# Shorter attention softmax pipeline, with the row-max hand-off, weight-turning steps and start-up work rescheduled across engines

A Trainium2 kernel in raw Bass, reviewed for correctness before it was run.

## The reference

~~~python
import numpy as np
import jax
import jax.numpy as jnp
def _softmax(x, axis=-1):
    return jax.nn.softmax(x, axis=axis)
def _gelu(x):
    return jax.nn.gelu(x, approximate=True)
def _silu(x):
    return jax.nn.silu(x)
def _sigmoid(x):
    return jax.nn.sigmoid(x)
def _layernorm(x, axis=-1, eps=1e-05):
    m = jnp.mean(x, axis=axis, keepdims=True)
    v = jnp.var(x, axis=axis, keepdims=True)
    return (x - m) / jnp.sqrt(v + eps)
def _scatter_add(tgt, idx, src, axis=0):
    return tgt.at[idx].add(src)
def _segment_sum(src, seg, n):
    return jax.ops.segment_sum(src, seg, n)
kernel_name = 'mk_decoder_preln_d1_seqx_r4_e86fe8'
def setup_inputs(seed: int=0):
    np.random.seed(seed)
    _w = jnp.asarray
    def _rec_inputs():
        import jax
        import jax.numpy as jnp
        _rk = jax.random.key(seed)
        x = -0.0002928 + 1 * jax.random.normal(jax.random.fold_in(_rk, 1), (16, 256, 512), jnp.float32)
        _lenS = 256 - jax.random.randint(jax.random.fold_in(_rk, 7), (16,), 0, max(1, 256 // 4) + 1, jnp.int32)
        _lenS2 = 256 - jax.random.randint(jax.random.fold_in(_rk, 8), (16,), 0, max(1, 256 // 4) + 1, jnp.int32)
        fside_S2_0 = -0.00337071 + 1.01897 * jax.random.normal(jax.random.fold_in(_rk, 11), (256,), jnp.float32)
        _ctx_2048P = jax.random.normal(jax.random.fold_in(_rk, 12), (16, 16, 512), jnp.float32)
        _ctx_2048c = jax.random.dirichlet(jax.random.fold_in(_rk, 512), 0.3 * jnp.ones((16,), jnp.float32), (16, 256))
        _ctx_2048t = jnp.einsum('bsk,bkd->bsd', _ctx_2048c, _ctx_2048P)
        _ctx_2048t = _ctx_2048t * jax.lax.rsqrt(jnp.mean(jnp.square(_ctx_2048t)) + 1e-12) * 0.953939
        ctx_2048 = 0.000675642 + 1.00031 * (_ctx_2048t + 0.3 * jax.random.normal(jax.random.fold_in(_rk, 612), (16, 256, 512), jnp.float32))
        return (x, fside_S2_0, ctx_2048)
    x, fside_S2_0, ctx_2048 = _rec_inputs()
    def _L0_attn_setup():
        import jax, jax.numpy as jnp
        import numpy as np
        EMBED_DIM = 512
        NUM_HEADS = 16
        HEAD_DIM = EMBED_DIM // NUM_HEADS
        SCALE = HEAD_DIM ** (-0.5)
        NEG = -9000000000000000.0
        def _act_quant(x):
            s = 127.0 / jnp.clip(jnp.max(jnp.abs(x), axis=-1, keepdims=True), 1e-05)
            return jnp.clip(jnp.round(x * s), -128.0, 127.0) / s
        def _weight_quant(w):
            s = 1.0 / jnp.clip(jnp.mean(jnp.abs(w)), 1e-05)
            return jnp.clip(jnp.round(w * s), -1.0, 1.0) / s
        def _bitlinear(x, w):
            xq = x + jax.lax.stop_gradient(_act_quant(x) - x)
            wq = w + jax.lax.stop_gradient(_weight_quant(w) - w)
            return jnp.einsum('bnc,oc->bno', xq, wq)
        key = jax.random.key(seed)
        k1, k2, k3 = jax.random.split(key, 3)
        x = jax.random.normal(k1, (2, 512, EMBED_DIM), dtype=jnp.float32)
        w_qkv = jax.random.normal(k2, (3 * EMBED_DIM, EMBED_DIM), dtype=jnp.float32) * EMBED_DIM ** (-0.5)
        w_proj = jax.random.normal(k3, (EMBED_DIM, EMBED_DIM), dtype=jnp.float32) * EMBED_DIM ** (-0.5)
        return {'x': x, 'w_qkv': w_qkv, 'w_proj': w_proj}
    _L0_attn_all = _L0_attn_setup()
    _L0_attn_in = {k: v for k, v in _L0_attn_all.items() if k in ('w_qkv', 'w_proj')}
    del _L0_attn_all
    def _L0_xattn_setup():
        import jax, jax.numpy as jnp
        import numpy as np
        key = jax.random.key(seed)
        ks = jax.random.split(key, 5)
        B, D, L, NH = (2, 256, 512, 8)
        H = D // NH
        return {'v': jax.random.normal(ks[0], (B, D, L), jnp.float32), 'k': jax.random.normal(ks[1], (H, L), jnp.float32) * 0.1, 'bias': jax.random.normal(ks[2], (D,), jnp.float32), 'x1': jax.random.normal(ks[3], (B, D, L), jnp.float32), 'x2': jax.random.normal(ks[4], (B, D, L), jnp.float32), 'num_heads': NH}
    _L0_xattn_all = _L0_xattn_setup()
    _L0_xattn_in = {k: v for k, v in _L0_xattn_all.items() if k in ('k',)}
    del _L0_xattn_all
    def _L0_ffn_setup():
        import jax, jax.numpy as jnp
        import numpy as np
        B, S, H, I = (1, 64, 512, 1536)
        def _quantized_matmul(x, w, scale):
            wq = w.astype(jnp.float8_e4m3fn).astype(x.dtype)
            y = jnp.einsum('bsi,io->bso', x, wq)
            return y * scale
        key = jax.random.key(seed)
        ks = jax.random.split(key, 7)
        return {'x': jax.random.normal(ks[0], (B, S, H), dtype=jnp.float32), 'gate_w': jax.random.normal(ks[1], (H, I), dtype=jnp.float32) * 0.02, 'up_w': jax.random.normal(ks[2], (H, I), dtype=jnp.float32) * 0.02, 'down_w': jax.random.normal(ks[3], (I, H), dtype=jnp.float32) * 0.02, 'gate_scale': jax.random.uniform(ks[4], (I,), dtype=jnp.float32, minval=0.5, maxval=1.5), 'up_scale': jax.random.uniform(ks[5], (I,), dtype=jnp.float32, minval=0.5, maxval=1.5), 'down_scale': jax.random.uniform(ks[6], (H,), dtype=jnp.float32, minval=0.5, maxval=1.5)}
    _L0_ffn_all = _L0_ffn_setup()
    _L0_ffn_in = {k: v for k, v in _L0_ffn_all.items() if k in ('gate_w', 'up_w', 'down_w', 'gate_scale', 'up_scale', 'down_scale')}
    del _L0_ffn_all
    return {'x': x, 'fside_S2_0': fside_S2_0, 'ctx_2048': ctx_2048, 'L0_attn_w_qkv': _L0_attn_in['w_qkv'], 'L0_attn_w_proj': _L0_attn_in['w_proj'], 'L0_xattn_k': _L0_xattn_in['k'], 'L0_ffn_gate_w': _L0_ffn_in['gate_w'], 'L0_ffn_up_w': _L0_ffn_in['up_w'], 'L0_ffn_down_w': _L0_ffn_in['down_w'], 'L0_ffn_gate_scale': _L0_ffn_in['gate_scale'], 'L0_ffn_up_scale': _L0_ffn_in['up_scale'], 'L0_ffn_down_scale': _L0_ffn_in['down_scale']}
def reference(x, fside_S2_0, ctx_2048, L0_attn_w_qkv, L0_attn_w_proj, L0_xattn_k, L0_ffn_gate_w, L0_ffn_up_w, L0_ffn_down_w, L0_ffn_gate_scale, L0_ffn_up_scale, L0_ffn_down_scale):
    import jax
    import jax.numpy as jnp
    def _L0_attn_ref(x, w_qkv, w_proj):
        import jax, jax.numpy as jnp
        import numpy as np
        EMBED_DIM = 512
        NUM_HEADS = 16
        HEAD_DIM = EMBED_DIM // NUM_HEADS
        SCALE = HEAD_DIM ** (-0.5)
        NEG = -9000000000000000.0
        def _act_quant(x):
            s = 127.0 / jnp.clip(jnp.max(jnp.abs(x), axis=-1, keepdims=True), 1e-05)
            return jnp.clip(jnp.round(x * s), -128.0, 127.0) / s
        def _weight_quant(w):
            s = 1.0 / jnp.clip(jnp.mean(jnp.abs(w)), 1e-05)
            return jnp.clip(jnp.round(w * s), -1.0, 1.0) / s
        def _bitlinear(x, w):
            xq = x + jax.lax.stop_gradient(_act_quant(x) - x)
            wq = w + jax.lax.stop_gradient(_weight_quant(w) - w)
            return jnp.einsum('bnc,oc->bno', xq, wq)
        B, N, C = x.shape
        H, D = (NUM_HEADS, HEAD_DIM)
        qkv = _bitlinear(x, w_qkv).reshape(B, N, 3, H, D)
        q, k, v = (qkv[:, :, 0], qkv[:, :, 1], qkv[:, :, 2])
        attn = jnp.einsum('bnhd,bmhd->bhnm', q, k) * SCALE
        causal = jnp.tril(jnp.ones((N, N), dtype=bool))
        attn = jnp.where(causal, attn, NEG)
        attn = jax.nn.softmax(attn, axis=-1)
        out = jnp.einsum('bhnm,bmhd->bnhd', attn, v).reshape(B, N, C)
        return _bitlinear(out, w_proj)
    def _L0_xattn_ref(v, k, bias, x1, x2, num_heads):
        import jax, jax.numpy as jnp
        import numpy as np
        B, D, L = v.shape
        H = D // num_heads
        fft_size = 2 * L
        vr = v.reshape(B, H, num_heads, L)
        x1r = x1.reshape(B, H, num_heads, L)
        x2r = x2.reshape(B, H, num_heads, L)
        kv = vr[:, :, :, None, :] * x2r[:, :, None, :, :]
        k_f = jnp.fft.rfft(k.astype(jnp.float32), n=fft_size)
        y = jnp.fft.irfft(jnp.fft.rfft(kv, n=fft_size) * k_f[None, :, None, None, :], n=fft_size)[..., :L]
        skip = bias.astype(jnp.float32).reshape(H, num_heads)[None, :, :, None, None]
        y = y + kv * skip
        out = jnp.einsum('bhijl,bhil->bhjl', y, x1r)
        return out.reshape(B, D, L)
    def _L0_ffn_ref(x, gate_w, up_w, down_w, gate_scale, up_scale, down_scale):
        import jax, jax.numpy as jnp
        import numpy as np
        B, S, H, I = (1, 64, 512, 1536)
        def _quantized_matmul(x, w, scale):
            wq = w.astype(jnp.float8_e4m3fn).astype(x.dtype)
            y = jnp.einsum('bsi,io->bso', x, wq)
            return y * scale
        gate = jax.nn.silu(_quantized_matmul(x, gate_w, gate_scale))
        up = _quantized_matmul(x, up_w, up_scale)
        fuse = gate * up
        return _quantized_matmul(fuse, down_w, down_scale)
    x = x + _L0_attn_ref(_layernorm(x, axis=-1), L0_attn_w_qkv, L0_attn_w_proj)
    x = x + _L0_xattn_ref(_layernorm(x, axis=-1), L0_xattn_k, fside_S2_0, ctx_2048, ctx_2048, 8)
    x = x + _L0_ffn_ref(_layernorm(x, axis=-1), L0_ffn_gate_w, L0_ffn_up_w, L0_ffn_down_w, L0_ffn_gate_scale, L0_ffn_up_scale, L0_ffn_down_scale)
    return x
_drawn_inputs = setup_inputs
def setup_inputs(seed=0):
    import zlib
    import numpy as np
    out = dict(_drawn_inputs(seed))
    spreads = {}
    factors = {'L0_ffn_gate_w': 3.397,
     'L0_ffn_up_w': 3.31,
     'L0_ffn_down_w': 3.302,
     'L0_ffn_gate_scale': 8.0,
     'L0_ffn_up_scale': 8.0,
     'L0_ffn_down_scale': 8.0}
    for name, (base, spread) in spreads.items():
        noise = np.random.default_rng([zlib.crc32(name.encode()), seed]).standard_normal(out[name].shape)
        drawn = base * np.exp(spread * noise) if base else spread * noise
        out[name] = jnp.asarray(drawn.astype(out[name].dtype))
    for name, factor in factors.items():
        out[name] = (out[name] * factor).astype(out[name].dtype)
    return out
~~~

## The kernel before

This version passed the check below.

Parts that the change does not touch are left out, as marked.

~~~python
from contextlib import ExitStack
import concourse.bass as bass
from concourse import mybir
F32 = mybir.dt.float32
F16 = mybir.dt.float16
BF16 = mybir.dt.bfloat16
I16 = mybir.dt.int16
I32 = mybir.dt.int32
ALU = mybir.AluOpType
ACT = mybir.ActivationFunctionType
AXIS = mybir.AxisListType
P = 128
RMAX = bass.bass_isa.ReduceOp.max
EPS = 1e-5
ROUND = 1.5 * 2.0 ** 23
MASKED = -1e30
FP8_STEP = 1.5 * 2.0 ** 20
FP8_MIN_NORMAL = 2.0 ** -6
EXPONENT = 0x7F800000
class Waits:
    def __init__(self, eng):
        self.eng, self.seen = eng, {}
# ... lines 23 to 45 left out
def decoder_kernel(nc, x, skip, ctx_in, w_qkv, w_proj, k_turned, w_gate, w_up, w_down,
                   gate_scale, up_scale, down_scale, x1_dram, wq8_dram, out):
    V, S, G, T, Y = nc.vector, nc.scalar, nc.gpsimd, nc.tensor, nc.sync
    B, N, C = x.shape
    HEADS, D = 16, C // 16
    CB = C // P
    NT = N // P
    M_HEADS, M_POS = k_turned.shape[0], N // k_turned.shape[0]
    INNER = w_gate.shape[1]
    IB = INNER // P
    SCORE_SCALE = float(D) ** -0.5
    PAIRS = HEADS // 2
    HALVES = 2
    H_HEADS = HEADS // HALVES
    HP = PAIRS // HALVES
    GQ = C // P
    R = P // D
    VW = D + 1
    WB = 4
    PIECE = 768
    PIECES = 2 * CB * INNER // PIECE
    NX, NPACK, NP = 8, 3, 3
    HIGH_ON_ACT = (1, 2, 3, 4, 5, 6, 7)
    with ExitStack() as ctx:
        def sb(where, name, shape, dt):
            return where.enter_context(nc.sbuf_tensor(name, shape, dt))
        def pb(where, name, shape, dt):
            return where.enter_context(nc.psum_tensor(name, shape, dt))
        def signal(name):
            return ctx.enter_context(nc.semaphore(name))
# ... lines 76 to 87 left out
        GROUP = 4
# ... lines 89 to 137 left out
        KEPT_BACK, LN_STEPS = 2, 4
        GROUPS = M_HEADS // GROUP
        MT = B * M_POS
        L = C
        LB = L // P
        HALF = MT * M_POS // 2
        HB = B // 2
        GN = GROUP * P
# ... lines 146 to 198 left out
        cbc_pe, cbc_done, xqT_pe, xqT_done = signal("cbc_pe"), signal("cbc"), signal("xqT_pe"), signal("xqT")
        wsum_dve, wsum_act, wtot_pe, wscale_done = signal("wsum_dve"), signal("wsum_act"), signal("wtot_pe"), signal("wscale")
        tern_dve, tern_act, wtr_pe = signal("tern_dve"), signal("tern_act"), signal("wtr_pe")
        wT_act, wT_dve = signal("wT_act"), signal("wT_dve")
        tab_pe, tab_done = signal("tab_pe"), signal("tab")
        qk_pe, qk_scaled, qk_high, qk_low = signal("qk_pe"), signal("qk_scaled"), signal("qk_high"), signal("qk_low")
        first_low = signal("first_low")
        packed = signals("packed", NPACK)
        v_pe, v_high, v_low = signal("v_pe"), signal("v_high"), signal("v_low")
        s_pe, max_done = signal("s_pe"), signal("max")
        negmax_done, mT_pe, mT_high, mT_low = signal("negmax"), signal("mT_pe"), signal("mT_high"), signal("mT_low")
        st_pe, exp_done = signal("st_pe"), signal("exp")
        high_act, high_dve, low_done = signal("p_high_act"), signal("p_high_dve"), signal("p_low")
        pv_pe, pv_out = signal("pv_pe"), signal("pv_out")
        o_mult, omax_done, ostep_done, oscale_done = signal("o_mult"), signal("omax"), signal("ostep"), signal("oscale")
        o_sum, o_round, c2_done = signal("o_sum"), signal("o_round"), signal("c2")
        oqT_pe, oqT_done = signal("oqT_pe"), signal("oqT")
        proj_pe, x1_done = signal("proj_pe"), signal("x1")
        fw_in, fw_stored = signals("fw_in", 2), signal("fw_stored")
        fw_mask, fw_pow_done, fw_scaled, fw_added, fw_taken = (signal("fw_mask"), signal("fw_pow"), signal("fw_scaled"),
                                                               signal("fw_added"), signal("fw_taken"))
        m_xin, m_cin, m_tin = signals("m_xin", GROUP), signal("m_cin"), signal("m_tin")
        m_xrows = signals("m_xrows", 2)
        m_toep, m_var, m_rstd, m_shift, m_v = (signal("m_toep"), signal("m_var"), signal("m_rstd"),
                                               signal("m_shift"), signal("m_v"))
        m_split, m_turned, m_ojoin, m_xsum = signal("m_split"), signal("m_turned"), signal("m_ojoin"), signal("m_xsum")
        m_ctr, m_cT, m_vtr, m_vT = signal("m_ctr"), signal("m_cT"), signal("m_vtr"), signal("m_vT")
        m_kvk, m_g, m_ck, m_oc = signal("m_kvk"), signal("m_g"), signal("m_ck"), signal("m_oc")
        m_kv, m_kvp, m_kvs = signal("m_kv"), signal("m_kvp"), signal("m_kvs")
        m_own, m_sh, m_shc = signal("m_own"), signal("m_sh"), signal("m_shc")
        m_y, m_zm, m_z, m_o, m_x2 = signal("m_y"), signal("m_zm"), signal("m_z"), signal("m_o"), signal("m_x2")
        gate_up_in = signal("gate_up_in")
        d_in = signals("d_in", 2)
        d_pow_done, d_added, d_taken = signal("d_pow"), signal("d_added"), signal("d_taken")
        mx_done, mall_done, bound_done = signal("mx"), signal("mall"), signal("bound")
        f_var, f_rstd, f_shift, f_n, f_nh, f_nl = (signal("f_var"), signal("f_rstd"), signal("f_shift"),
                                                   signal("f_n"), signal("f_nh"), signal("f_nl"))
        f_turned = signal("f_turned")
        f_tr, f_T, f_gu, f_silu, f_fuse = signal("f_tr"), signal("f_T"), signal("f_gu"), signal("f_silu"), signal("f_fuse")
        f_fh, f_fl, f_down, f_y, f_out = signal("f_fh"), signal("f_fl"), signal("f_down"), signal("f_y"), signal("f_out")
        f_stored = signals("f_stored", 2)
        PROB = HP + 4
        EXP, HIGH, LOW, WEIGH, WEIGHED = (PROB + i for i in (1, 2, 3, 4, 5))
        FINISH = WEIGHED + PAIRS
        LOAD_AHEAD = 3
        NORM_AT, PROJECT_AT = -2 * PAIRS - 8 - LOAD_AHEAD, -PAIRS - 5
        PREFETCH_AT, PREFETCHED_AT = B * PAIRS - 2, B * PAIRS + PROB
        STEPS = range(PROJECT_AT, B * PAIRS + FINISH + 5)
        OUT_ROUND_AT, OUT_TURN_AT, OUT_COPY_AT, OUT_AT, X1_AT = (4, 5), (6, 7), (7, 8), (10, 11), (11, 12)
        NEXT_TURN_AT, NEXT_COPY_AT, NEXT_OUT_AT = (5, 6), (6, 7), 7
        def out_count(b, t):
            return 2 * b + t + 1 if b < B - 2 else 2 * (B - 2) + 2 * t + b - (B - 2) + 1
        X_ROUND_AT, X_TURN_AT, X_COPY_AT = (6, 7), (8, 9), (9, 10)
        V_AT, V_SPLIT_AT = (13, 15), (14, 16)
        FIRST_V_AT, FIRST_V_SPLIT_AT = (17, 19), (18, 20)
        V_WEIGHTS_AT, PROJ_WEIGHTS_AT, LOAD_PIECES_AT = (-1, 0), (1, 2), 3
        OUT_SCALE_AT, OUT_SIGN_AT = -1, 0
        FIRST_LOW_ON_DVE = (2, 3)
        def pair(t, lag):
            n = t - lag
            return n if 0 <= n < B * PAIRS else None
        def batches(t, begin, steps, first=0):
            for b in range(first, B):
                k = t - begin - b * PAIRS
                if 0 <= k < steps:
                    yield b, k
        def project_steps(t):
            for b, k in batches(t, PROJECT_AT, PAIRS + 13):
                if b > 0 or k >= PAIRS:
                    yield b, k
        def v_step(b, k, split):
            at = (FIRST_V_SPLIT_AT if split else FIRST_V_AT) if b == 0 else (V_SPLIT_AT if split else V_AT)
            return at.index(k) if k in at else None
        def halves(t):
            for use in range(max(0, t // HP - 2), t // HP + 1):
                k = t - (use + 1) * HP
                if 0 <= k < 4 and use < HALVES * B:
                    yield use, k
        MASK_AT, CLAMP_AT, FACTOR_AT, ADD_AT, TAKE_AT, STORE_AT = 2, 3, 4, 11, 12, 13
        WEIGHT_BOUND_AT, REDUCE_AT = (PIECES - 1) * PAIRS + CLAMP_AT + 1, (B - 1) * PAIRS + FINISH + 1
        def piece(t, at):
            n, k = divmod(t - at, PAIRS)
            return n if k == (0 if n else 4) and 0 <= n < PIECES else None
        wq8 = wq8_dram.rearrange("m n p c -> m (n p c)").rearrange("m (n p c) -> m n p c", p=P, c=PIECE)
        def high_done(n):
            b, p = divmod(n, PAIRS)
            if p in HIGH_ON_ACT:
                return high_act, b * len(HIGH_ON_ACT) + HIGH_ON_ACT.index(p) + 1
            other = [i for i in range(PAIRS) if i not in HIGH_ON_ACT]
            return high_dve, b * len(other) + other.index(p) + 1
        W_ORDER = (1, 0, 2, 3)
        def wT_by_act(i, ob):
            return i == 0 or (i >= 2 and ob % 2 == 0)
        def wT_copies(i, ob, by_act):
            done = W_ORDER[:W_ORDER.index(i)]
            return (sum(wT_by_act(j, o) == by_act for j in done for o in range(WB))
                    + sum(wT_by_act(i, o) == by_act for o in range(ob + 1)))
        def w_turned(i, ob):
# ... lines 297 to 302 left out
        def turning(t):
            for i, at in ((2, V_WEIGHTS_AT), (3, PROJ_WEIGHTS_AT)):
                if t in at:
                    yield i, range(2 * at.index(t), 2 * at.index(t) + 2)
# ... lines 307 to 340 left out
        HEAD_STEPS = 2 * LB
        GROUP_STEPS = GROUP * HEAD_STEPS
        NORM_STEPS, UNITS, UNIT_STEPS = 7, 2 * IB + 2 * GROUP, 2 * IB + 2 * GROUP + 3
        GROUP_NORM_AT = GROUP_STEPS + 2
        UNIT_AT = GROUP_NORM_AT + NORM_STEPS
        MIX_STEPS = M_HEADS * HEAD_STEPS
        ALL_STEPS = UNIT_AT + (GROUPS - 1) * GROUP_STEPS + UNIT_STEPS
        DOWN_ORDER = [(t, half) for j in range(0, GROUP, 2) for half in range(2) for t in (j, j + 1)]
        DOWN_END = [2 * IB + DOWN_ORDER.index((t, 1)) for t in range(GROUP)]
        PREPARE_STEPS = 9
        SHARED_FROM, SHARED_STEPS, SHARED_ROWS = GROUP + 1, 6, (0, 2, 1, 3)
# ... lines 352 to 359 left out
        SCALE_DOWN_AT = 20
# ... lines 361 to 365 left out
        C_TURNED_FROM, V_TURNED_FROM = 2, 5
        O_TURNED_FROM = GROUP
# ... lines 368 to 375 left out
        PLANES = [use for h in range(M_HEADS) for use, there in
# ... lines 377 to 384 left out
        DOWN_AT, DOWN_PACE = 3, 5
# ... lines 386 to 400 left out
        def tensor_program(tensor):
# ... lines 402 to 454 left out
            def row_max(n):
# ... lines 456 to 467 left out
                T.matmul(s_qk[:, 4:6, :], ident_b[:], mask_qk[:], start=False, stop=True).then_inc(s_pe, 1)
            def turn_max(use):
                bank = misc1.take(("mT", use), w, (mT_low, use + 1))
                w.wait_ge(negmax_done, use + 1)
# ... lines 472 to 474 left out
            def probabilities(n):
                b, p = divmod(n, PAIRS)
                use = n // HP
                pack, nt = packs[b % NPACK], nmT[use % 2]
                def scores(to, h, key, query, first):
# ... lines 480 to 513 left out
                w.wait_ge(o_round, NT * b + t + 1)
                bank = misc1.take(("oqT", b, t), w, (oqT_done, 2 * b + t + 1))
                for cb in range(CB):
                    made = T.transpose(bank[:, cb * P:(cb + 1) * P], o_sb[:, t, cb * P:(cb + 1) * P], ident[:])
                made.then_inc(oqT_pe, 1)
            def project_out(b, t):
                bank = misc1.take(("proj", b, t), w, (x1_done, out_count(b, t)))
                w.wait_ge(oqT_done, 2 * b + t + 1)
                wT_ready(w, 3)
                for cb in range(CB):
                    made = T.matmul(bank[:], oqT[:, cb, t * P:(t + 1) * P], wprojT[:, cb, :],
                                    start=cb == 0, stop=cb == CB - 1)
                made.then_inc(proj_pe, 1)
            def turn_c(h, banks):
                bank = banks.take(("cT", h), w, (m_cT, h + 1))
                w.wait_ge(m_cin, 16 * (h + 1))
                for lb in range(LB):
                    made = T.transpose(bank[:, lb * P:(lb + 1) * P], c_sb[:, lb * P:(lb + 1) * P], ident[:])
                made.then_inc(m_ctr, 1)
            bank = misc1.take("tab", w, (tab_done, 1))
            w.wait_ge(const_done, C_BASE)
            w.wait_ge(tables_in, 48)
            T.transpose(bank[:, 0:2 * IB], rows_s[:], ident[0:2 * IB, 0:2 * IB]).then_inc(tab_pe, 1)
            weight_total(0, 4, 0)
            for j in range(2):
                turn_xq(0, j)
            turn_weights(1)
            turn_weights(0)
            spread_c(0)
            for g2 in range(4):
                multiply_qk(0, g2)
            for j in range(2):
                turn_xq(1, j)
            spread_c(1)
            for t in STEPS:
                if (n := pair(t, WEIGH)) is not None:
                    weigh(n)
                if (n := pair(t, 0)) is not None:
                    row_max(n)
                if (n := pair(t, PROB)) is not None:
                    probabilities(n)
                for b, k in batches(t, FINISH, 14):
                    if b < B - 2:
                        if k in OUT_TURN_AT:
                            turn_oq(b, OUT_TURN_AT.index(k))
                        if k in OUT_AT:
                            project_out(b, OUT_AT.index(k))
                    elif b == B - 2:
                        if k in NEXT_TURN_AT:
                            turn_oq(b, NEXT_TURN_AT.index(k))
                        if k == NEXT_OUT_AT:
                            project_out(b, 0)
                    elif k == 0:
                        turn_oq(b, 0)
                        project_out(b, 0)
                        project_out(b - 1, 1)
                        turn_oq(b, 1)
                        project_out(b, 1)
                for i, blocks in turning(t):
                    turn_weights(i, blocks)
                if t == OUT_SCALE_AT:
                    weight_total(4, 1, 1)
                for b, k in project_steps(t):
                    if k < 4:
                        multiply_qk(b, k)
                    elif (i := v_step(b, k, False)) is not None:
                        multiply_v(b, i)
                for b, k in batches(t, NORM_AT, LOAD_AHEAD + 11, 2):
                    for j in range(2):
                        if k == LOAD_AHEAD + X_TURN_AT[j]:
                            turn_xq(b, j)
                    if k == LOAD_AHEAD + 9:
                        spread_c(b)
                for use, k in halves(t):
                    if k == 1:
                        turn_max(use)
                if t == PREFETCHED_AT:
                    turn_c(0, misc1)
            misc2.freed[:] = misc1.freed[:2]
            w.wait_ge(*misc1.freed[2])
            w.wait_ge(max_done, B * PAIRS)
            def turn_v(h):
                bank = misc2.take(("vT", h), w, (m_vT, h + 1))
                w.wait_ge(m_v, h + 1)
                for lb in range(LB):
                    made = T.transpose(bank[:, lb * P:(lb + 1) * P], v_sb[:, lb * P:(lb + 1) * P], ident[:])
                made.then_inc(m_vtr, 1)
            def prepare(h, k):
                if k == 2 and 0 < h < C_TURNED_FROM:
                    turn_c(h, misc2)
                if k == 3 and h < V_TURNED_FROM:
                    turn_v(h)
            def tap(h, d):
                return toep[h % 2][:, d * P:(d + 1) * P]
            def keys_values(h, kb, half):
                w.wait_ge(*kv_made(h, kb))
                return kv[LB * (h % 2) + kb][:, half * HB:(half + 1) * HB, :, :].rearrange("p b j i -> p (b j i)")
            def mix_shared(h, s):
                part, half = divmod(s, 2)
                w.wait_ge(m_kvs, 3 * (h - SHARED_FROM) + part + 1)
                w.wait_ge(m_zm, 2 * LB * GROUP)
                w.wait_ge(m_shc, n_shared(h, s) - 1)
                T.matmul(shared_bank[:], tap(h, (2, 0, 1)[part]),
                         (kv_sum, kv12, kv_sum)[part][:, half * HB:(half + 1) * HB, :, :].rearrange("p b j i -> p (b j i)"),
                         start=True, stop=True).then_inc(m_sh, 1)
            def mix(h, s):
                lb, half, n = row_of(h, s), s % 2, 2 * LB * h + s
                to = row_bank(n)[:]
                w.wait_ge(m_toep, h + 1)
                if h >= GROUP:
                    w.wait_ge(m_zm, n - 1)
                elif n >= 6:
                    w.wait_ge(m_zm, n - 5)
                if h < SHARED_FROM:
                    for kb in range(lb + 1):
                        made = T.matmul(to, tap(h, lb - kb), keys_values(h, kb, half), start=kb == 0, stop=kb == lb)
                elif lb == 0:
# ... lines 631 to 707 left out
        def vector_program(vector):
            w = Waits(vector)
            chain = Chain(w, vec_step)
            def stats_in(b):
                xs, sm = x_sb[b % NX], small[b % 4]
                w.wait_ge(x_in[b % 4], 16 * (b // 4 + 1))
# ... lines 714 to 737 left out
            def weight_scale(n, chunks, at, use):
# ... lines 739 to 744 left out
                V.reciprocal(ws[:, at + 1:at + 2], ws[:, at:at + 1]).then_inc(wscale_done, 1)
            def ternary(i):
                w.wait_ge(wscale_done, 1)
                w.wait_ge(wsum_act, 2)
# ... lines 749 to 789 left out
            def take_max(n):
                b, p = divmod(n, PAIRS)
                w.wait_ge(s_pe, n + 1)
                V.tensor_reduce(out=blockmax[b % 2][:, p, :], in_=s_qk[:, 0:6, :], op=ALU.max, axis=AXIS.X,
                                negate=True).then_inc(max_done, 1)
            def join_max(use):
                b, half = divmod(use, HALVES)
                bm, nm = blockmax[b % 2][:, half * HP:(half + 1) * HP, :], negmax[use % 2]
                w.wait_ge(const_done, C_PART1)
                w.wait_ge(max_done, HP * (use + 1))
                if use >= 2:
                    w.wait_ge(mT_pe, use - 1)
                V.tensor_reduce(out=nm[:, 1, 0:H_HEADS], in_=bm[:, :, 0:4].rearrange("p a (h m) -> p a h m", m=2),
                                op=ALU.min, axis=AXIS.X)
                V.tensor_reduce(out=nm[:, 0, 0:H_HEADS], in_=bm[:, :, 4:6].unsqueeze(3),
                                op=ALU.min, axis=AXIS.X).then_inc(negmax_done, 1)
            def low_max(use):
                nt, bank = nmT[use % 2], misc1.of["mT", use]
                w.wait_ge(mT_high, use + 1)
# ... lines 809 to 874 left out
                add_out(b, 0)
                add_out(b - 1, 1)
            def mask_piece(n):
                wT_ready(w, 3)
                w.wait_ge(fw_in[n % 2], 16 * (n // 2 + 1))
                if n >= 2:
                    w.wait_ge(fw_taken, n - 1)
                V.tensor_scalar(fw_pow[n % 2][:].bitcast(I32), fw_raw[n % 2][:].bitcast(I32), EXPONENT, None,
                                ALU.bitwise_and).then_inc(fw_mask, 1)
            def clamp_piece(n):
                m, at = divmod(n, PIECES // 2)
                w.wait_ge(fw_mask, n + 1)
                V.tensor_scalar(fw_pow[n % 2][:], fw_pow[n % 2][:], FP8_MIN_NORMAL, None, ALU.max, ALU.max,
                                accum_out=wmax[:, m, at:at + 1]).then_inc(fw_pow_done, 1)
            def weight_bound():
                chain.step(V.tensor_reduce(out=mx[:, 0:2], in_=wmax[:], op=ALU.max, axis=AXIS.X))
                w.wait_ge(tab_done, 1)
                chain.wait()
                V.tensor_reduce(out=mx[:, 2:4], in_=cols[:, 0:2 * IB].rearrange("p (m b) -> p m b", m=2), op=ALU.max,
                                axis=AXIS.X, apply_absolute_value=True).then_inc(mx_done, 1)
            stats_in(0)
            w.wait_ge(tab_pe, 1)
            V.tensor_copy(cols[:], misc1.of["tab"][:, 0:2 * IB]).then_inc(tab_done, 1)
            magnitude(0, WB, 0)
            max_in(0)
            magnitude(2, WB // 2, 2)
            scale_in(0)
            weight_scale(4, 3, 0, 0)
            ternary(1)
            chain.step(V.tensor_tensor(ws[:, 4:5], ws[:, 0:1], ws[:, 0:1], ALU.mult))
            chain.wait()
            V.tensor_scalar(ws[:, 4:5], ws[:, 4:5], SCORE_SCALE, None, ALU.mult).then_inc(wscale_done, 1)
            copy_weights(1)
            stats_in(1)
            chain.step(V.tensor_scalar(o_sb[:, :, C], ones[:, 0:NT], ws[:, 1:2], EPS, ALU.mult, ALU.mult))
            for g2 in range(4):
                scale_qk(0, g2)
            for g2 in FIRST_LOW_ON_DVE:
                low_first(g2)
            max_in(1)
            scale_in(1)
            magnitude(3, WB, 4)
            ternary(2)
            for t in STEPS:
                if (n := pair(t, 1)) is not None:
                    take_max(n)
                for i, blocks in turning(t - 1):
                    copy_weights(i, blocks)
                if t == OUT_SCALE_AT + 1:
                    weight_scale(1, 1, 2, 1)
                    w.wait_ge(wscale_done, 3)
                    chain.step(V.tensor_tensor(ws[:, 5:6], ws[:, 0:1], ws[:, 2:3], ALU.mult))
                for use, k in halves(t):
                    if k == 3:
                        low_max(use)
                if (n := pair(t, HIGH)) is not None and n % PAIRS not in HIGH_ON_ACT:
                    high_part(n)
                for b, k in batches(t, FINISH, 14):
                    if b < B - 1:
                        finish(b, k)
                    elif k == 0:
                        finish_last()
                for b, k in project_steps(t):
                    if 1 <= k < 5:
                        scale_qk(b, k - 1)
                    if (i := v_step(b, k, True)) is not None:
                        split_v(b, i)
                for b, k in batches(t, NORM_AT, LOAD_AHEAD + 11, 2):
                    if k == LOAD_AHEAD:
                        stats_in(b)
                    elif k == LOAD_AHEAD + 4:
                        max_in(b)
                    elif k == LOAD_AHEAD + 5:
                        scale_in(b)
                for use, k in halves(t):
                    if k == 0:
                        join_max(use)
                if (n := piece(t, MASK_AT)) is not None:
                    mask_piece(n)
                if (n := piece(t, CLAMP_AT)) is not None:
                    clamp_piece(n)
                if t == WEIGHT_BOUND_AT:
                    weight_bound()
            scored(w)
            def prepare(h, k):
                xs, sm = x_grp[h // GROUP % 3][:, h % GROUP, :], mstat[h % 2]
                mean, var, rstd, opposite = (sm[:, 6 + j:7 + j] for j in range(4))
                if k == 0:
                    w.wait_ge(m_xin[h % GROUP], 16 * (h // GROUP + 1))
                    if h < 2:
                        w.wait_ge(m_xrows[h], 32)
                    else:
                        w.wait_ge(m_v, h - 1)
                    chain.step(V.bn_stats(sm[:, 0:6], xs))
                    chain.wait()
                    chain.step(V.bn_aggr(sm[:, 6:8], sm[:, 0:6]))
                    chain.wait()
                    V.tensor_scalar(opposite, mean, -1.0, None, ALU.mult).then_inc(m_var, 1)
                    V.tensor_scalar(rstd, var, EPS, None, ALU.add).then_inc(m_var, 1)
                if k in (4, 5) and not on_gpsimd(h):
                    lb = k - 4
                    w.wait_ge(m_cT, h + 1)
                    w.wait_ge(m_vT, h + 1)
                    if h >= 2:
                        w.wait_ge(m_y, 2 * LB * (h - 1))
                    V.tensor_tensor(
                        kv[LB * (h % 2) + lb][:],
                        vT[:, lb, :].rearrange("p (b i) -> p b i", b=B).unsqueeze(2).broadcast_to([P, B, M_POS, M_POS]),
                        cT[h % 2][:, lb, :].rearrange("p (b j) -> p b j", b=B).unsqueeze(3).broadcast_to([P, B, M_POS, M_POS]),
                        ALU.mult).then_inc(m_kv, 1)
            def sum_skip(h):
                w.wait_ge(m_kvk, h + 1)
                if h > 0:
                    w.wait_ge(m_ck, h)
                V.tensor_reduce(out=g_skip[:], in_=kv_skip[:], op=ALU.add, axis=AXIS.X).then_inc(m_g, 1)
            def weigh_sum(n):
                h, s = divmod(n, 2 * LB)
                lb, half = row_of(h, s), s % 2
# ... lines 993 to 1109 left out
        def scalar_program(scalar):
# ... lines 1111 to 1175 left out
            def high_qk(b, g2):
# ... lines 1177 to 1180 left out
                S.activation(qkhl[b % 2][:, qk, 0, g0:g0 + 2, :], qkt[n % 3][:], ACT.Copy).then_inc(qk_high, 1)
            def high_max(use):
                w.wait_ge(mT_pe, use + 1)
                w.wait_ge(const_done, C_ONCE)
                if use >= 2:
                    w.wait_ge(st_pe, HP * (use - 1))
                S.activation(nmT[use % 2][0:32, :], misc1.of["mT", use][0:32, 0:N], ACT.Copy).then_inc(mT_high, 1)
            def exponentials(n):
# ... lines 1189 to 1257 left out
            def copy_cT(h, banks):
                w.wait_ge(m_ctr, h + 1)
                if h >= 2:
                    w.wait_ge(m_z, 2 * LB * (h - 1))
                    w.wait_ge(m_ck, h - 1)
                S.activation(cT[h % 2][:].rearrange("p a b -> p (a b)"), banks.of["cT", h][:], ACT.Copy).then_inc(m_cT, 1)
            S.dma_start(rows_s[0:IB, :], gate_scale.rearrange("(b p) -> b p", p=P)).then_inc(tables_in, 16)
            S.dma_start(rows_s[IB:2 * IB, :], up_scale.rearrange("(b p) -> b p", p=P)).then_inc(tables_in, 16)
            S.dma_start(skips[:].rearrange("p h i -> p (h i)"), skip.rearrange("(o n) -> o n", o=1).broadcast_to([P, N])).then_inc(tables_in, 16)
            moments(0)
            normalise(0)
            magnitude(1, 0, 1)
            step_in(0)
            magnitude(2, WB // 2, 3)
            for i in range(NT):
                round_in(0, i)
            round_weights(0)
            diagonal(0)
            sign_weights(0)
            for j in range(2):
                copy_xqT(0, j)
            copy_weights(0)
            copy_c(0)
            moments(1)
            high_qk(0, 0)
            high_qk(0, 1)
            high_qk(0, 2)
            high_qk(0, 3)
            normalise(1)
            step_in(1)
            for i in range(NT):
                round_in(1, i)
            diagonal(1)
            for j in range(2):
                copy_xqT(1, j)
            copy_c(1)
            for t in STEPS:
                if (n := pair(t, WEIGHED)) is not None:
                    weighed(n)
                if (n := pair(t, EXP)) is not None:
                    exponentials(n)
                for i, blocks in turning(t - 1):
                    copy_weights(i, blocks)
                if (n := pair(t, HIGH)) is not None and n % PAIRS in HIGH_ON_ACT:
                    high_part(n)
                for b, k in batches(t, FINISH, 14):
                    if b < B - 1:
                        finish(b, k)
                    elif k == 0:
                        finish_last()
                for b, k in project_steps(t):
                    if 2 <= k < 6:
                        high_qk(b, k - 2)
                for b, k in batches(t, NORM_AT, LOAD_AHEAD + 11, 2):
                    if k == LOAD_AHEAD + 1:
                        moments(b)
                    if k == LOAD_AHEAD + 3:
                        normalise(b)
                    if k == LOAD_AHEAD + 5:
                        step_in(b)
                    for i in range(NT):
                        if k == LOAD_AHEAD + X_ROUND_AT[i]:
                            round_in(b, i)
                    if k == LOAD_AHEAD + 8:
                        diagonal(b)
                    for j in range(2):
                        if k == LOAD_AHEAD + X_COPY_AT[j]:
                            copy_xqT(b, j)
                    if k == LOAD_AHEAD + 10:
                        copy_c(b)
                for use, k in halves(t):
                    if k == 2:
                        high_max(use)
                if t == OUT_SIGN_AT:
                    round_weights(3)
                    sign_weights(3)
                if (n := piece(t, FACTOR_AT)) is not None:
                    scale_piece(n)
                if t == PREFETCHED_AT:
                    projected(w)
                    turn_taps(0)
                    copy_cT(0, misc1)
            scored(w)
            def prepare(h, k):
                if k == 0 and h > 0:
                    turn_taps(h)
                if k == (2 if h < V_TURNED_FROM else 1):
                    xs, sm = x_grp[h // GROUP % 3][:, h % GROUP, :], mstat[h % 2]
                    w.wait_ge(m_shift, h + 1)
                    if h < V_TURNED_FROM:
                        w.wait_ge(m_vtr, h)
                    else:
                        w.wait_ge(m_vT, h)
                    if n_transfer(h - 2) > 0:
                        w.wait_ge(m_xsum, n_transfer(h - 2))
                    S.activation(v_sb[:], xs, ACT.Identity, bias=sm[:, 9:10], scale=sm[:, 8:9]).then_inc(m_v, 1)
                if k == 2:
                    if h >= V_TURNED_FROM:
                        split_v(h)
                    if h >= C_TURNED_FROM:
                        join_c(h)
                    elif h > 0:
                        copy_cT(h, misc2)
                if k == 3 and h >= V_TURNED_FROM:
                    join_v(h)
                elif k == 3:
                    w.wait_ge(m_vtr, h + 1)
                    if h > 0:
                        w.wait_ge(m_kv, kv_counts(h)[0])
                        w.wait_ge(m_kvp, kv_counts(h)[1])
                    S.activation(vT[:].rearrange("p a b -> p (a b)"), misc2.of["vT", h][:], ACT.Copy).then_inc(m_vT, 1)
            def split(what, h, src):
                w.wait_ge(m_turned, 16 * (n_planes(what, h) - 1))
                S.activation(planes[:], words(src).rearrange("p n s -> p s n"), ACT.Copy).then_inc(m_split, 1)
# ... lines 1372 to 1463 left out
        def gpsimd_program(gpsimd):
# ... lines 1465 to 1537 left out
            for t in STEPS:
# ... lines 1539 to 1542 left out
                for b, k in project_steps(t):
                    if 3 <= k < 7:
                        low_qk(b, k - 3)
                for b, k in batches(t, NORM_AT, LOAD_AHEAD + 11, 2):
                    if k == LOAD_AHEAD + 2:
                        power_in(b)
                if (n := piece(t, ADD_AT)) is not None:
# ... lines 1550 to 1685 left out
        def sync_program(sync):
# ... lines 1687 to 1745 left out
            for t in STEPS:
# ... lines 1747 to 1749 left out
                for b, k in project_steps(t):
                    if k == 7:
                        pack_qk(b)
                for b, k in batches(t, NORM_AT, LOAD_AHEAD + 11, 4):
                    if k == 0:
                        load_x(b)
                if t == LOAD_PIECES_AT:
                    load_piece(0)
                    load_piece(1)
# ... lines 1759 to 1857 left out
_INS = ["x", "fside_S2_0", "ctx_2048", "L0_attn_w_qkv", "L0_attn_w_proj", "L0_xattn_k", "L0_ffn_gate_w",
        "L0_ffn_up_w", "L0_ffn_down_w", "L0_ffn_gate_scale", "L0_ffn_up_scale", "L0_ffn_down_scale"]
def kernel(**inputs):
# ... lines 1861 to 1865 left out
    for name in _INS:
# ... lines 1867 to 1870 left out
        args.append(nc.dram_tensor(f"in_{name}", a.shape, mybir.dt.from_np(a.dtype), kind="ExternalInput").ap())
    b, n, c = inputs["x"].shape
    inner = inputs["L0_ffn_gate_w"].shape[1]
    x1 = nc.dram_tensor("x1_scratch", (b * n, c), F32, kind="Internal").ap()
    wq8 = nc.dram_tensor("wq8_scratch", (2, c * inner // (P * 512), P, 512), F16, kind="Internal").ap()
    out = nc.dram_tensor("out_y", (b, n, c), F32, kind="ExternalOutput").ap()
# ... lines 1877 to 1880 left out
~~~

## The change

The change cuts the lag between the row-maximum pass and the probabilities by two steps, so `PROB` goes from `HP + 4` to `HP + 2` and every later stage follows. To meet the shorter lag, `join_max`, `turn_max`, `high_max` and `low_max` run at k = 0, 0, 1, 2 instead of 0, 1, 2, 3, and earlier within their steps. The value and output weights are turned a few steps later, `ternary(2)` moves into the loop, and the statistics of batch 2 are taken before it, which balances the start-up. The arithmetic is meant to stay the same.

~~~diff
--- before.py
+++ after.py
@@ -236,9 +236,9 @@
         f_turned = signal("f_turned")
         f_tr, f_T, f_gu, f_silu, f_fuse = signal("f_tr"), signal("f_T"), signal("f_gu"), signal("f_silu"), signal("f_fuse")
         f_fh, f_fl, f_down, f_y, f_out = signal("f_fh"), signal("f_fl"), signal("f_down"), signal("f_y"), signal("f_out")
         f_stored = signals("f_stored", 2)
-        PROB = HP + 4
+        PROB = HP + 2
         EXP, HIGH, LOW, WEIGH, WEIGHED = (PROB + i for i in (1, 2, 3, 4, 5))
         FINISH = WEIGHED + PAIRS
         LOAD_AHEAD = 3
         NORM_AT, PROJECT_AT = -2 * PAIRS - 8 - LOAD_AHEAD, -PAIRS - 5
@@ -250,10 +250,10 @@
             return 2 * b + t + 1 if b < B - 2 else 2 * (B - 2) + 2 * t + b - (B - 2) + 1
         X_ROUND_AT, X_TURN_AT, X_COPY_AT = (6, 7), (8, 9), (9, 10)
         V_AT, V_SPLIT_AT = (13, 15), (14, 16)
         FIRST_V_AT, FIRST_V_SPLIT_AT = (17, 19), (18, 20)
-        V_WEIGHTS_AT, PROJ_WEIGHTS_AT, LOAD_PIECES_AT = (-1, 0), (1, 2), 3
-        OUT_SCALE_AT, OUT_SIGN_AT = -1, 0
+        V_WEIGHTS_AT, PROJ_WEIGHTS_AT, LOAD_PIECES_AT = (1, 2), (4, 5), 6
+        OUT_SCALE_AT, OUT_SIGN_AT = -1, 1
         FIRST_LOW_ON_DVE = (2, 3)
         def pair(t, lag):
             n = t - lag
             return n if 0 <= n < B * PAIRS else None
@@ -551,8 +551,11 @@
                 if (n := pair(t, 0)) is not None:
                     row_max(n)
                 if (n := pair(t, PROB)) is not None:
                     probabilities(n)
+                for use, k in halves(t):
+                    if k == 0:
+                        turn_max(use)
                 for b, k in batches(t, FINISH, 14):
                     if b < B - 2:
                         if k in OUT_TURN_AT:
                             turn_oq(b, OUT_TURN_AT.index(k))
@@ -583,11 +586,8 @@
                         if k == LOAD_AHEAD + X_TURN_AT[j]:
                             turn_xq(b, j)
                     if k == LOAD_AHEAD + 9:
                         spread_c(b)
-                for use, k in halves(t):
-                    if k == 1:
-                        turn_max(use)
                 if t == PREFETCHED_AT:
                     turn_c(0, misc1)
             misc2.freed[:] = misc1.freed[:2]
             w.wait_ge(*misc1.freed[2])
@@ -912,22 +912,26 @@
             for g2 in FIRST_LOW_ON_DVE:
                 low_first(g2)
             max_in(1)
             scale_in(1)
+            stats_in(2)
             magnitude(3, WB, 4)
-            ternary(2)
             for t in STEPS:
                 if (n := pair(t, 1)) is not None:
                     take_max(n)
+                for use, k in halves(t):
+                    if k == 0:
+                        join_max(use)
+                    if k == 2:
+                        low_max(use)
                 for i, blocks in turning(t - 1):
                     copy_weights(i, blocks)
+                if t == OUT_SCALE_AT:
+                    ternary(2)
                 if t == OUT_SCALE_AT + 1:
                     weight_scale(1, 1, 2, 1)
                     w.wait_ge(wscale_done, 3)
                     chain.step(V.tensor_tensor(ws[:, 5:6], ws[:, 0:1], ws[:, 2:3], ALU.mult))
-                for use, k in halves(t):
-                    if k == 3:
-                        low_max(use)
                 if (n := pair(t, HIGH)) is not None and n % PAIRS not in HIGH_ON_ACT:
                     high_part(n)
                 for b, k in batches(t, FINISH, 14):
                     if b < B - 1:
@@ -939,17 +943,14 @@
                         scale_qk(b, k - 1)
                     if (i := v_step(b, k, True)) is not None:
                         split_v(b, i)
                 for b, k in batches(t, NORM_AT, LOAD_AHEAD + 11, 2):
-                    if k == LOAD_AHEAD:
+                    if k == LOAD_AHEAD and b > 2:
                         stats_in(b)
                     elif k == LOAD_AHEAD + 4:
                         max_in(b)
                     elif k == LOAD_AHEAD + 5:
                         scale_in(b)
-                for use, k in halves(t):
-                    if k == 0:
-                        join_max(use)
                 if (n := piece(t, MASK_AT)) is not None:
                     mask_piece(n)
                 if (n := piece(t, CLAMP_AT)) is not None:
                     clamp_piece(n)
@@ -1295,8 +1296,11 @@
                 if (n := pair(t, WEIGHED)) is not None:
                     weighed(n)
                 if (n := pair(t, EXP)) is not None:
                     exponentials(n)
+                for use, k in halves(t):
+                    if k == 1:
+                        high_max(use)
                 for i, blocks in turning(t - 1):
                     copy_weights(i, blocks)
                 if (n := pair(t, HIGH)) is not None and n % PAIRS in HIGH_ON_ACT:
                     high_part(n)
@@ -1324,11 +1328,8 @@
                         if k == LOAD_AHEAD + X_COPY_AT[j]:
                             copy_xqT(b, j)
                     if k == LOAD_AHEAD + 10:
                         copy_c(b)
-                for use, k in halves(t):
-                    if k == 2:
-                        high_max(use)
                 if t == OUT_SIGN_AT:
                     round_weights(3)
                     sign_weights(3)
                 if (n := piece(t, FACTOR_AT)) is not None:
~~~

## The check

The check is the build for the chip, then a run in the instruction-level simulator with its race detector on. The run must end, and the outputs must be finite and agree with the reference within bounds. The ways it can end:

A. it passes
B. a data race: two accesses to the same memory (SBUF, PSUM or DRAM) that nothing orders, a PSUM bank conflict among them
C. a semaphore race: a wait that different increments can meet, or an increment or clear that is not ordered with a wait and can change what the wait sees
D. deadlock or hang: instructions wait on each other for ever, whether the build finds the cycle, the simulator stops, or the run times out
E. NaN or inf turns up in an output or on the way
F. wrong values: finite, but they differ from the reference by more than the check allows
G. a read of memory that was never written or still holds another tile's data, or an access out of bounds
H. the build refuses the kernel: no space, an operand or instruction that the hardware rules do not allow, or a check of the builder such as low-precision accumulation
I. the chip stops the program with an error

## The review, before the run

The change alters only the order of work, so the risks are ordering, bank reuse and circular waits. Numbers: `PAIRS` = 8, `HP` = 4, `PROJECT_AT` = -13, `PROB` = 6, `FINISH` = 19.

**Row-max chain alone.** For use u, `take_max(4u+3)` and `join_max(u)` run in vector step 4u+4. `turn_max(u)` runs in tensor step 4u+4 and `high_max(u)` in scalar step 4u+5. `low_max(u)` runs in vector step 4u+6, the step in which tensor runs `probabilities(4u)`. Each waits on its predecessor's count, so the chain closes.

**`nmT`, `negmax`, `blockmax`.** The waits `st_pe, HP * (use - 1)` and `mT_pe, use - 1` are unchanged and still cover the previous user. `blockmax` stays in vector order behind `max_done`. Safe.

**Weights.**
- `ternary(2)` at step -1 precedes `turn_weights(2)` at steps 1 and 2.
- `wscale_done` still goes 1, 2, 3, with the third at step 0, before `round_weights(3)` at step 1.
- Turning keeps `W_ORDER`, so the `wT_copies` counts hold.
- `multiply_v(0, 0)` at step 4 needs weight 2, copied in steps 2 and 3.
- `mask_piece(0)` at step 6 follows that step's `copy_weights(3, ...)` and waits with `wT_ready(w, 3)`.

**`stats_in(2)`.** It uses `small[2]` and `x_in[2]`, keeps batch order, and `b > 2` prevents a second call. Safe.

**PSUM ring `misc1`, least trusted.** `misc2.freed[:] = misc1.freed[:2]` and `misc1.freed[2]` point to three banks. With `s_qk` and the transposed scores at two banks each and one for the weighted values, three remain of the eight. The turned weights, `multiply_qk` and `multiply_v` therefore very likely draw from `misc1` too. `wT_copies(i, ob, by_act)` looks like a per-block release condition, so one bank per block. `take` waits for the bank's previous owner.

The maximum's bank is released only by `low_max`: `misc1.take(("mT", use), w, (mT_low, use + 1))`.

Steady state, tensor takes by t mod 8:
- 0: mT, v0, xq0
- 1: oq0, xq1, c
- 2: oq1, v1
- 3: qk0
- 4: mT, qk1
- 5: proj0, qk2
- 6: proj1, qk3

The third take after an mT falls in the next step, after that step's `row_max`. Vector can then reach `low_max`, so this is tight but live.

Start-up, tensor step 4:
- `turn_max(0)` now runs right after `probabilities`, and `PROJ_WEIGHTS_AT = (4, 5)` puts `turn_weights(3, [0, 1])` in the same step.
- `FIRST_V_AT` = 17 gives `multiply_v(0, 0)` at -13 + 17 = 4, and `multiply_qk(2, 1)` is there as well.
- The order is mT0 (bank a), w3[0] (b), w3[1] (c), v(0,0) (a again), qk(2,1).
- v(0,0) must wait for `mT_low >= 1`, which comes from `low_max(0)` in vector step 6.
- Before that, vector step 5 runs `split_v(0, 0)` (`FIRST_V_SPLIT_AT` = 18), which needs v(0,0). It also runs `scale_qk(2, 1)`, which needs qk(2,1). Vector step 6 starts with `take_max(5)`, which needs tensor step 5.

Tensor waits for vector and vector for tensor: a cycle. A fourth bank would only move it to qk(2,1).

The old order was live under the same model. `turn_max(0)` came last in step 5, followed by v(0,1) and qk(2,3) in step 6. The next take was v(1,0) in step 8, after `low_max(0)` in vector step 7 could run. The old step 1 also had four takes, but its first bank was a weight bank freed by a copy that needs nothing later.

The finding fails only if at least two of the four takes after mT0 use other banks; the bodies of those functions are not shown.

**Tail.** `PREFETCHED_AT` and the last projections shift by two together, so their order is kept. `PREFETCH_AT` stays at 126. Its consumers wait on semaphores, for example `m_cin`.

**Numerics, shapes, build rules.** No operand changed.

Chances: A 0.27, B 0.05, C 0.01, D 0.62, E 0.01, F 0.02, G 0.01, H 0.01, I 0.00.

Forecast: D.

## The result

The version deadlocked.

~~~text
DeadlockException: Deadlock detected!
simulate(): machine quiescent with 49 timeline(s) still parked — deadlock:
  core 0 I-10099: parked on SemWait { wait: SyncWait { sync_type: semaphore, id: 155, ant_name: Some("v_pe"), wait_mode: sem_ge_imm, wait_value: Some(1), wait_reg: None }, receive_overhead_ns: 11 }
  core 0 I-14858: parked on SemWait { wait: SyncWait { sync_type: semaphore, id: 142, ant_name: Some("wtr_pe"), wait_mode: sem_ge_imm, wait_value: Some(15), wait_reg: None }, receive_overhead_ns: 8 }
  core 0 I-14860: parked on DeviceAcquire { device: Engine { engine: Activation, component: WAIT_STAGE }, role: OTHER, parts: DeviceParts { mask: 65535, mode: 0 } }
  core 0 I-14863: parked on DeviceAcquire { device: Engine { engine: Activation, component: WAIT_STAGE }, role: OTHER, parts: DeviceParts { mask: 65535, mode: 0 } }
  core 0 I-18124: parked on SemWait { wait: SyncWait { sync_type: semaphore, id: 149, ant_name: Some("qk_high"), wait_mode: sem_ge_imm, wait_value: Some(10), wait_reg: None }, receive_overhead_ns: 35 }
  core 0 I-18126: parked on DeviceAcquire { device: Engine { engine: Pool, component: WAIT_STAGE }, role: OTHER, parts: DeviceParts { mask: 65535, mode: 0 } }
  core 0 I-18128: parked on DeviceAcquire { device: Engine { engine: Pool, component: WAIT_STAGE }, role: OTHER, parts: DeviceParts { mask: 65535, mode: 0 } }
  core 0 I-18130: parked on DeviceAcquire { device: Engine { engine: Pool, component: WAIT_STAGE }, role: OTHER, parts: DeviceParts { mask: 65535, mode: 0 } }
  core 0 I-18132: parked on DeviceAcquire { device: Engine { engine: Pool, component: WAIT_STAGE }, role: OTHER, parts: DeviceParts { mask: 65535, mode: 0 } }
  core 0 I-18134: parked on DeviceAcquire { device: Engine { engine: Pool, component: WAIT_STAGE }, role: OTHER, parts: DeviceParts { mask: 65535, mode: 0 } }
  core 0 I-18136: parked on DeviceAcquire { device: Engine { engine: Pool, component: WAIT_STAGE }, role: OTHER, parts: DeviceParts { mask: 65535, mode: 0 } }
  core 0 I-18138: parked on DeviceAcquire { device: Engine { engine: Pool, component: WAIT_STAGE }, role: OTHER, parts: DeviceParts { mask: 65535, mode: 0 } }
  core 0 I-20172: parked on SemWait { wait: SyncWait { sync_type: semaphore, id: 143, ant_name: Some("wT_act"), wait_mode: sem_ge_imm, wait_value: Some(8), wait_reg: None }, receive_overhead_ns: 0 }
  core 0 I-301: parked on DeviceAcquire { device: Engine { engine: PE, component: WAIT_STAGE }, role: OTHER, parts: DeviceParts { mask: 65535, mode: 0 } }
[cut]
~~~

## The repair

A later version passed the same check. Against the failing version:

~~~diff
--- before.py
+++ after.py
@@ -245,19 +245,19 @@
         PREFETCH_AT, PREFETCHED_AT = B * PAIRS - 2, B * PAIRS + PROB
         STEPS = range(PROJECT_AT, B * PAIRS + FINISH + 5)
         OUT_ROUND_AT, OUT_TURN_AT, OUT_COPY_AT, OUT_AT, X1_AT = (4, 5), (6, 7), (7, 8), (10, 11), (11, 12)
         NEXT_TURN_AT, NEXT_COPY_AT, NEXT_OUT_AT = (5, 6), (6, 7), 7
         def out_count(b, t):
             return 2 * b + t + 1 if b < B - 2 else 2 * (B - 2) + 2 * t + b - (B - 2) + 1
         X_ROUND_AT, X_TURN_AT, X_COPY_AT = (6, 7), (8, 9), (9, 10)
         V_AT, V_SPLIT_AT = (13, 15), (14, 16)
         FIRST_V_AT, FIRST_V_SPLIT_AT = (17, 19), (18, 20)
-        V_WEIGHTS_AT, PROJ_WEIGHTS_AT, LOAD_PIECES_AT = (1, 2), (4, 5), 6
+        V_WEIGHTS_AT, PROJ_WEIGHTS_AT, LOAD_PIECES_AT = (1, 2), (3, 5), 6
         OUT_SCALE_AT, OUT_SIGN_AT = -1, 1
         FIRST_LOW_ON_DVE = (2, 3)
         def pair(t, lag):
             n = t - lag
             return n if 0 <= n < B * PAIRS else None
         def batches(t, begin, steps, first=0):
             for b in range(first, B):
                 k = t - begin - b * PAIRS
                 if 0 <= k < steps:
@@ -272,19 +272,19 @@
         def halves(t):
             for use in range(max(0, t // HP - 2), t // HP + 1):
                 k = t - (use + 1) * HP
                 if 0 <= k < 4 and use < HALVES * B:
                     yield use, k
         MASK_AT, CLAMP_AT, FACTOR_AT, ADD_AT, TAKE_AT, STORE_AT = 2, 3, 4, 11, 12, 13
         WEIGHT_BOUND_AT, REDUCE_AT = (PIECES - 1) * PAIRS + CLAMP_AT + 1, (B - 1) * PAIRS + FINISH + 1
         def piece(t, at):
             n, k = divmod(t - at, PAIRS)
-            return n if k == (0 if n else 4) and 0 <= n < PIECES else None
+            return n if k == (0 if n else 6) and 0 <= n < PIECES else None
         wq8 = wq8_dram.rearrange("m n p c -> m (n p c)").rearrange("m (n p c) -> m n p c", p=P, c=PIECE)
         def high_done(n):
             b, p = divmod(n, PAIRS)
             if p in HIGH_ON_ACT:
                 return high_act, b * len(HIGH_ON_ACT) + HIGH_ON_ACT.index(p) + 1
             other = [i for i in range(PAIRS) if i not in HIGH_ON_ACT]
             return high_dve, b * len(other) + other.index(p) + 1
         W_ORDER = (1, 0, 2, 3)
         def wT_by_act(i, ob):
@@ -915,20 +915,18 @@
             scale_in(1)
             stats_in(2)
             magnitude(3, WB, 4)
             for t in STEPS:
                 if (n := pair(t, 1)) is not None:
                     take_max(n)
                 for use, k in halves(t):
                     if k == 0:
                         join_max(use)
-                    if k == 2:
-                        low_max(use)
                 for i, blocks in turning(t - 1):
                     copy_weights(i, blocks)
                 if t == OUT_SCALE_AT:
                     ternary(2)
                 if t == OUT_SCALE_AT + 1:
                     weight_scale(1, 1, 2, 1)
                     w.wait_ge(wscale_done, 3)
                     chain.step(V.tensor_tensor(ws[:, 5:6], ws[:, 0:1], ws[:, 2:3], ALU.mult))
                 if (n := pair(t, HIGH)) is not None and n % PAIRS not in HIGH_ON_ACT:
@@ -944,18 +942,21 @@
                     if (i := v_step(b, k, True)) is not None:
                         split_v(b, i)
                 for b, k in batches(t, NORM_AT, LOAD_AHEAD + 11, 2):
                     if k == LOAD_AHEAD and b > 2:
                         stats_in(b)
                     elif k == LOAD_AHEAD + 4:
                         max_in(b)
                     elif k == LOAD_AHEAD + 5:
                         scale_in(b)
+                for use, k in halves(t):
+                    if k == 1:
+                        low_max(use)
                 if (n := piece(t, MASK_AT)) is not None:
                     mask_piece(n)
                 if (n := piece(t, CLAMP_AT)) is not None:
                     clamp_piece(n)
                 if t == WEIGHT_BOUND_AT:
                     weight_bound()
             scored(w)
             def prepare(h, k):
                 xs, sm = x_grp[h // GROUP % 3][:, h % GROUP, :], mstat[h % 2]
~~~

## Which parts matter

Each of these was run through the same check:

- only the part of the repair at lines 254 to 254 (from `V_WEIGHTS_AT, PROJ_WEIGHTS_AT, LOAD_PIECES_AT = (1, 2), (4, 5), 6`) of the failing version: passed the check
- only the part of the repair at lines 281 to 281 (from `return n if k == (0 if n else 4) and 0 <= n < PIECES else None`) of the failing version: deadlocked, as before
- only the part of the repair at lines 924 to 925 (from `if k == 2:`) of the failing version: deadlocked, as before
- only the part of the repair at lines 953 to 953 (from `if (n := piece(t, MASK_AT)) is not None:`) of the failing version: deadlocked, as before

## Why

**Fault.** Two changed lines meet in tensor step 4. `turn_max` moved ahead of the other takes and to `k == 0`, so use 0 runs at t = 4. `PROJ_WEIGHTS_AT` became `(4, 5)`.

Tensor step 4, in code order:
- `row_max(4)`
- `turn_max(0)`
- `turn_weights(3, [0, 1])`
- `multiply_v(0, 0)` (k = 17)
- `multiply_qk(2, 1)` (k = 1)

With one `misc1` bank per turned block and three banks, the takes go a, b, c, and then a again for `multiply_v(0, 0)`. Bank a belongs to mT0. It is released at `(mT_low, use + 1)`, that is, after `low_max(0)`.

Vector, in code order:
- Step 5: `copy_weights(3, [0, 1])`, then `split_v(0, 0)` (k = 18).
- Step 6: `take_max(5)`, then `low_max(0)` (k = 2).

`split_v(0, 0)` comes before `low_max(0)` on vector, and it waits for `multiply_v(0, 0)` on tensor. `multiply_v(0, 0)` waits for the bank that `low_max(0)` frees. That closes the cycle.

**The message.**
- `v_pe` with value 1 is the first V product, which never ran.
- `wtr_pe` with value 15: weights 1, 0 and 2 make 12 turned blocks, so 15 is block 2 of weight 3, turned in tensor step 5. ACT copies even blocks of weight 3. It has block 0 and stands in its step 6.
- `wT_act` with value 8 counts 4 + 2 + 2 ACT copies for weights 0, 2 and 3, so it waits for that same block.
- `qk_high` with value 10 is `high_qk(2, 1)`. ACT would run it in step 6, after the copy on which it is parked.

Tensor therefore got past weight 3's first two blocks but not past `multiply_v(0, 0)`. The value weight was copied in steps 2 and 3, which leaves the bank as the likely cause. With four banks `split_v(0, 0)` would have passed and vector would have parked on `qk_pe` instead, so the message fits three.

**Repair.** Line 254, `(4, 5)` to `(3, 5)`, passed the check alone and removes the cause.
- Step 3 now takes w3[0], w3[1] and qk(2,0).
- Step 4 takes mT0, v(0,0) and qk(2,1), one bank each.
- In step 5, w3[2] takes mT0's bank after `row_max(5)`. Vector can finish step 5, pass `take_max(5)` and reach `low_max(0)`, and none of that needs w3[2].

The wait is still there, but it no longer loops.

**Parts that do not cure it.**
- Line 281 moves the first FFN weight piece two steps later. Alone it deadlocked.
- Lines 924 to 925 alone remove the only call of `low_max`, so that run says little about the move.
- The insertion at 953 alone adds a call at `k == 1`, at the end of vector step 5. That is behind `split_v(0, 0)` in the same step, so vector parks before it.
- The move of `low_max` as a pair was not run. By the same order it would not break the cycle.

**Not settled.** The cut hides tensor's own semaphore wait. The bodies of `turn_weights`, `multiply_v` and `split_v` and the size of `misc1` are not printed. Whether keeping `PROJ_WEIGHTS_AT` at `(1, 2)`, or leaving `turn_max` later in the step, would also pass was not run.

## On a chip

It would hang on a chip too: the waits are semaphore waits in the engines' own programs, and the increments they need lie behind other parked waits. The Trainium skill's page "Debugging Trainium Hangs" lists an unsatisfiable set of semaphore waits as a cause of kernel hangs, and says that an execute which outlives its timeout comes back as `NRT_TIMEOUT` or status 1204. No chip run is shown.

## The review in hindsight

The review was right in both letter and mechanism. The deciding step was listing tensor step 4 in code order, "mT0 (bank a), w3[0] (b), w3[1] (c), v(0,0) (a again), qk(2,1)", and then asking what vector must pass before `low_max(0)`. The parked wait on `v_pe` value 1 is the one it predicted for `split_v(0, 0)`.

Three inferences carried it: the three banks, that the turned weights and V products draw from them, and one bank per turned block. All were stated as inferences. The message agrees with them. It also shows that the fallback "A fourth bank would only move it to qk(2,1)" did not apply, because vector stopped at the V product.

The review also compared the old order and showed why that one was live, which separates this cycle from a pipeline that is merely tight. It named no remedy. The same table of takes shows one: weight 3's first two blocks fit in step 3, where only qk(2,0) is taken, and that is the line that passed alone.

## What to carry to other kernels

When a schedule change moves work that draws on a rotating set of banks, write out the takes of each step in code order and find which take gets the moved tile's bank. Then check that the engine which frees that bank can reach the release without first needing the blocked take or anything behind it. Calling the release a step earlier does not help if it still stands behind the wait in the same engine's program; the run with the added `low_max` at `k == 1` still deadlocked.
